# A change to a kernel

A Trainium2 kernel in Tile. Each change is traced through the code before it is run; then its result is given, and at the end why.

## The kernel

This version passes the check below. Parts that the changes do not touch are left out, as marked.

~~~python
import math
from contextlib import ExitStack
import numpy as np
import concourse.bass as bass
import concourse.tile as tile
from concourse import mybir
from concourse._compat import with_exitstack
from concourse.masks import make_identity
F32 = mybir.dt.float32
BF16 = mybir.dt.bfloat16
AF = mybir.ActivationFunctionType
ALU = mybir.AluOpType
AX = mybir.AxisListType
P = 128
D = 128
S = 1024
NB = 2
MT = S // P
NT = NB * MT
NL = 2
# ... lines 21 to 23 left out
_COLS = {}
_ROWS = {}
def _lay(table, entries):
    at = 0
# ... lines 28 to 31 left out
NCOL = _lay(
# ... lines 33 to 40 left out
NROW = _lay(
# ... lines 42 to 49 left out
_SM = {}
# ... lines 51 to 54 left out
class K:
    def col(self, name, i=0, n=P):
        at, _ = _COLS[name]
        return self.cols[:n, at + i : at + i + 1]
    def row(self, name, i=0, n=None):
        at, size = _ROWS[name]
        return self.rows[:, at + i : at + i + (n or size)]
    def sm(self, name, i=0, n=1):
        at, _ = _SM[name]
        return self.small_c[:, at + i : at + i + n]
    def big(self):
        return self.ps_big.tile([P, 1024], F32, tag="big", name=self.name("big"))
    def tr(self):
        return self.ps_tr.tile([P, 512], F32, tag="tr", name=self.name("tr"))
    def mm(self):
        return self.ps_mm.tile([P, 512], F32, tag="mm", name=self.name("mm"))
    def name(self, base):
        self.n += 1
        return f"{base}{self.n}"
def layer_norm(k, pool, src, dst, n):
    nc = k.nc
    st = pool.tile([P, n, 6], F32, tag="ln_st", name=k.name("ln_st"))
    mv = pool.tile([P, n, 2], F32, tag="ln_mv", name=k.name("ln_mv"))
    rs = pool.tile([P, n], F32, tag="ln_rs", name=k.name("ln_rs"))
    for i in range(n):
        nc.vector.bn_stats(st[:, i, :], src[:, i, :])
        nc.vector.bn_aggr(mv[:, i, :], st[:, i, :])
    nc.scalar.activation(rs, mv[:, :, 1], AF.Sqrt, bias=k.eps)
    nc.vector.reciprocal(rs, rs)
    for i in range(n):
        nc.vector.tensor_scalar(
            dst[:, i, :], src[:, i, :], mv[:, i, 0:1], rs[:, i : i + 1], ALU.subtract, ALU.mult
        )
def to_features(k, src, dst, n, g=None, b=None):
    nc = k.nc
    for j in range(0, n, 4):
        ps = k.tr()
        for i in range(4):
            nc.tensor.transpose(ps[:, i * P : (i + 1) * P], src[:, j + i, :], k.ident)
        cut = dst[:, j * P : (j + 4) * P]
        if g is None:
            nc.scalar.copy(cut, ps)
        else:
            nc.scalar.activation(cut, ps, AF.Identity, bias=b, scale=g)
# ... lines 99 to 113 left out
def norm_tiles(k, pool, src, dst, n):
    nc = k.nc
    st = pool.tile([P, n, 6], F32, tag="ln_st", name=k.name("ln_st"))
    mv = pool.tile([P, n, 2], F32, tag="ln_mv", name=k.name("ln_mv"))
    rs = pool.tile([P, n], F32, tag="ln_rs", name=k.name("ln_rs"))
    for i in range(n):
        nc.vector.bn_stats(st[:, i, :], src[:, i, :])
        nc.vector.bn_aggr(mv[:, i, :], st[:, i, :])
    nc.gpsimd.tensor_scalar(rs, mv[:, :, 1], 1e-5, None, ALU.add)
    nc.gpsimd.tensor_tensor(rs, rs, k.mhalf[:, :n], ALU.pow)
    mn = pool.tile([P, n], F32, tag="ln_mn", name=k.name("ln_mn"))
    nc.gpsimd.tensor_scalar(mn, mv[:, :, 0], -1.0, None, ALU.mult)
    for i in range(n):
        nc.gpsimd.tensor_scalar(
            dst[:, i, :], src[:, i, :], mn[:, i : i + 1], rs[:, i : i + 1], ALU.add, ALU.mult
        )
# ... lines 130 to 137 left out
class BlockA:
    def __init__(self, k, es):
        nc = k.nc
        self.k = k
        self.p1 = es.enter_context(k.tc.tile_pool(name="a1", bufs=1))
        self.p2 = es.enter_context(k.tc.tile_pool(name="a2", bufs=2))
        self.p3 = es.enter_context(k.tc.tile_pool(name="a3", bufs=3))
        p1 = self.p1
        self.b1s = p1.tile([P, 8], F32, name="b1s")
        at = _COLS["a_b1"][0]
        nc.vector.tensor_scalar(self.b1s, k.cols[:, at : at + 8], 0.851, None, ALU.mult)
        self.bks = p1.tile([P, 2], F32, name="bks")
        at = _COLS["a_bk"][0]
        nc.vector.tensor_scalar(self.bks, k.cols[:, at : at + 2], 0.125, None, ALU.mult)
        self.last = lambda: None
        self.q, self.kk, self.v = [], [], []
        for b in range(NB):
            self.q.append(p1.tile([P, S], F32, name=f"q{b}"))
            self.kk.append(p1.tile([P, S], F32, name=f"kk{b}"))
            self.v.append(p1.tile([P, MT, D], F32, name=f"v{b}"))
    def x(self, b):
        return self.k.xi[:, b * MT : (b + 1) * MT]
    def features(self, b, g, bias):
        k = self.k
        x = self.x(b)
        xn = self.p2.tile([P, MT, D], F32, tag="xn", name=k.name("xn"))
        hT = self.p2.tile([P, S], F32, tag="hT", name=k.name("hT"))
        def half(j):
# ... lines 166 to 169 left out
    def prep(self, l, b):
        k, nc = self.k, self.k.nc
        hT, steps = self.features(b, k.col("a_g1", l), k.col("a_b1n", l))
        q, kk, v = self.q[b], self.kk[b], self.v[b]
        bv = k.row("a_bv", l * D, D)[:, None, :].to_broadcast([P, 4, D])
        def keys(j):
            cut = slice(j * 512, (j + 1) * 512)
# ... lines 177 to 181 left out
        def queries(j):
            cut = slice(j * 512, (j + 1) * 512)
# ... lines 184 to 202 left out
    def core(self, l, b, st):
        k, nc = self.k, self.k.nc
        q, kk, v = self.q[b], self.kk[b], self.v[b]
        def score(qt):
            s = k.ps_a.tile([P, 2, S], F32, tag="s", name=k.name("s"))
            for j in range(2):
                for h in range(2):
                    rows = slice(h * 64, (h + 1) * 64)
                    cut = slice(j * 512, (j + 1) * 512)
# ... lines 212 to 226 left out
        def value(qt):
# ... lines 228 to 244 left out
            cut = slice(qt % 4 * P, qt % 4 * P + P)
# ... lines 246 to 251 left out
        def project(g):
# ... lines 253 to 256 left out
            for t in range(4):
                for h in range(2):
                    rows = slice(h * 64, (h + 1) * 64)
# ... lines 260 to 263 left out
            rs = self.p3.tile([P, 2, 4], F32, tag="rs", name=k.name("rs"))
# ... lines 265 to 279 left out
    def mlp(self, l, b):
# ... lines 281 to 283 left out
        hid = self.p1.tile([P, 4, S], F32, tag="hid", name=k.name("hid"))
        def up(c, j):
            i = l * 4 + c
            cut = slice(j * 512, (j + 1) * 512)
            ps = k.mm()
            nc.tensor.matmul(
                ps, k.a_w1[:, l, c * P : (c + 1) * P], hT[:, cut], start=True, stop=True
            )
            sg = self.p2.tile([P, 512], F32, tag="sg", name=k.name("sg"))
            k.table_user = nc.scalar.activation(
                sg, ps, AF.Tanh, bias=self.b1s[:, i : i + 1], scale=0.851
            ).ins
            nc.gpsimd.tensor_scalar(sg, sg, 0.5, 0.5, ALU.mult, ALU.add)
            nc.vector.scalar_tensor_tensor(
                hid[:, c, cut], ps, k.col("a_b1", i), sg, ALU.add, ALU.mult
            )
        def down(j):
            ps = k.tr()
            for i in range(4):
                m = j * 4 + i
                for c in range(4):
                    nc.tensor.matmul(
                        ps[:, i * D : (i + 1) * D], hid[:, c, m * P : (m + 1) * P],
                        k.a_w2[:, l, c, :], start=(c == 0), stop=(c == 3),
                    )
            add_tiles(k, x[:, j * 4 : j * 4 + 4], ps)
# ... lines 310 to 316 left out
def stage_a(k, later):
    nc = k.nc
    with ExitStack() as es:
# ... lines 320 to 324 left out
        units = [(l, b, {}) for l in range(NL) for b in range(NB)]
        first(0)
        l, b, st = units[0]
# ... lines 328 to 331 left out
        for i, (l, b, st) in enumerate(units):
# ... lines 333 to 338 left out
        for b in range(NB):
            cut = slice(b * MT, (b + 1) * MT)
# ... lines 341 to 355 left out
class BlockB:
    def __init__(self, k, es):
        nc = k.nc
        self.k = k
        self.p1 = es.enter_context(k.tc.tile_pool(name="b1", bufs=1))
        self.p2 = es.enter_context(k.tc.tile_pool(name="b2", bufs=2))
        self.p3 = es.enter_context(k.tc.tile_pool(name="b3", bufs=3))
        self.since, self.last = [k.table_user], None
        self.v = [[self.p1.tile([P, 8, 65], F32, name=f"v{b}{i}") for i in range(3)] for b in range(NB)]
        self.vs = [[self.p1.tile([P, 8, 65], F32, name=f"vs{b}{i}") for i in range(2)] for b in range(NB)]
        for b in range(NB):
            for t in self.v[b]:
                nc.gpsimd.memset(t[:, :, 64:], 1.0)
        self.tabs = {}
        self.preload()
# ... lines 371 to 384 left out
    def tables(self, l):
# ... lines 386 to 389 left out
        for i, n in enumerate(("b_qks", "b_qksr")):
            dst = self.p2.tile([P, MT, 2, 64], F32, tag=f"tab{i}", name=k.name("tab"))
            for j in range(2):
                sc = k.row(n, (l * 2 + j) * 64, 64)[:, None, :].to_broadcast([P, MT, 64])
# ... lines 394 to 397 left out
    def prep(self, l, b, j, st):
# ... lines 399 to 405 left out
        ps = k.tr()
        for i in range(4):
            nc.tensor.transpose(ps[:, i * P : (i + 1) * P], self.x(b)[:, j * 4 + i, :], k.ident)
        for e in range(2):
            rows = slice(e * 64, e * 64 + 64)
            nc.scalar.copy(st["hT"][rows, j * 512 + e : j * 512 + e + 512], ps[rows])
    def project(self, l, b, m, st):
# ... lines 413 to 416 left out
        for j in range(2):
            cut = slice(j * 512, (j + 1) * 512)
# ... lines 419 to 454 left out
        flat = raw.rearrange("p h d -> p (h d)")
        nc.gpsimd.tensor_tensor(flat, flat, t2.rearrange("p j h d -> p (j h d)"), ALU.add)
        st["flat", m] = flat
    def score(self, l, b, m, st):
        k, nc = self.k, self.k.nc
        flat = st.pop(("flat", m))
        qT = self.p2.tile([P, 4, P], F32, tag="qT", name=k.name("qT"))
        kT = self.p2.tile([P, 4, 192], F32, tag=f"kT{b}", name=k.name("kT"))
# ... lines 463 to 465 left out
            nc.gpsimd.tensor_copy(kT[:, :, :64], st["kT"][:, :, 128:])
        for j in range(2):
            ps = k.tr()
            for c in range(4):
                at = j * 512 + c * P
# ... lines 471 to 478 left out
        for c in range(4):
            for w in range(2):
                for e in range(2):
                    rows = slice(e * 64, (e + 1) * 64)
# ... lines 483 to 487 left out
        nc.vector.tensor_reduce(nm, s4, AX.X, ALU.max, negate=True)
# ... lines 489 to 493 left out
        flat = pr.rearrange("p h t -> p (h t)")
# ... lines 495 to 521 left out
        ps = k.tr()
# ... lines 523 to 526 left out
        ps = k.mm()
# ... lines 528 to 533 left out
    def mlp(self, l, b, j, st):
        k, nc = self.k, self.k.nc
        x = self.x(b)
        t = slice(j * 4, j * 4 + 4)
        ps = k.tr()[:, :256].rearrange("p (i d) -> p i d", d=64)
# ... lines 539 to 549 left out
        nc.scalar.copy(xs[:, :, 64:], ps)
        norm_tiles(k, self.p3, xs, xs, 4)
        h2 = self.p2.tile([P, 512], F32, tag="h2", name=k.name("h2"))
        to_features(k, xs, h2, 4, k.col("b_g", l), k.col("b_b", l))
        b2 = k.row("b_b2", l * D, D)[:, None, :].to_broadcast([P, 4, D])
        nc.gpsimd.tensor_tensor(x[:, t], x[:, t], b2, ALU.add)
        hid = self.p1.tile([P, 3, 512], F32, tag="hid", name=k.name("hid"))
        gelus = []
        for c, (c0, cw) in enumerate(CH):
            ag = (k.mm(), k.tr())
# ... lines 560 to 565 left out
            ins = nc.scalar.activation(
                gl[:cw], ag[1][:cw], AF.Gelu, bias=k.col("b_b1g", l * 3 + c, cw)
            ).ins
            self.after(ins, [self.last] + self.since)
            gelus.append(ins)
            nc.vector.scalar_tensor_tensor(
                hid[:cw, c, :], ag[0][:cw], k.col("b_b1a", l * 3 + c, cw), gl[:cw], ALU.add, ALU.mult
# ... lines 573 to 575 left out
        ps = k.mm()
        for i in range(4):
            for c, (c0, cw) in enumerate(CH):
                nc.tensor.matmul(
                    ps[:, i * D : (i + 1) * D], hid[:cw, c, i * P : (i + 1) * P], k.b_w2[:cw, l, c, :],
# ... lines 581 to 583 left out
    def ticks(self, b):
        k, nc = self.k, self.k.nc
        sts = [{}, {}]
        n = NL * MT
        out = []
        for g in range(n + 4):
            def tick(g=g):
                for at, group in ((g - 2, self.mix), (g - 1, self.score), (g, self.project)):
                    if 0 <= at < n:
                        group(at // MT, b, at % MT, sts[at // MT])
                at = g - 3
                if at >= 0 and at % 4 == 3:
                    l, j = at // MT, at % MT // 4
# ... lines 597 to 599 left out
                    else:
                        cut = slice(b * MT + j * 4, b * MT + j * 4 + 4)
                        nc.gpsimd.tensor_tensor(k.xo[:, cut], k.xo[:, cut], k.xi[:, cut], ALU.add)
            out.append(tick)
        return [lambda j=j: self.prep(0, b, j, sts[0]) for j in range(2)], out
def stage_b(k):
    with ExitStack() as es:
        bl = BlockB(k, es)
        (p0, t0), (p1, t1) = bl.ticks(0), bl.ticks(1)
        for f in p0 + p1:
            f()
        lag = 2
        for i in range(len(t0) + lag):
            if i < len(t0):
                t0[i]()
            if i >= lag:
                t1[i - lag]()
def load_c(k, w, I):
    nc = k.nc
    k.c_qkv = w.tile([P, 384], F32, name="c_qkv")
    k.c_rq = w.tile([P, 32], F32, name="c_rq")
    k.c_rkv = w.tile([P, 64], F32, name="c_rkv")
    k.c_rout = w.tile([32, D], F32, name="c_rout")
    k.c_out = w.tile([P, D], F32, name="c_out")
    nc.sync.dma_start(k.c_qkv, I["L1_attn_qkv_w"])
    nc.sync.dma_start(k.c_rq, I["L1_attn_rq_w"])
# ... lines 626 to 634 stand in the diff
            if i < len(t0):
# ... lines 636 to 645 stand in the diff
        self.p6 = es.enter_context(k.tc.tile_pool(name="c6", bufs=5))
    def steps(self, b):
        st = {}
        out = [lambda j=j: self.prep(b, j, st) for j in range(2)]
        out.append(lambda: self.latent_keys(b, st))
        last = None
        for m in range(MT):
            for slot in range(4):
                def both(m=m, slot=slot, last=last):
                    if last:
                        self.turn(b, *last, st)
                    self.score(b, m, slot, st)
                out.append(both)
                last = (m, slot)
            def end(m=m, last=last):
                self.turn(b, *last, st)
                self.values(b, m, st)
            out.append(end)
            last = None
            if m % 2:
# ... lines 666 to 671 stand in the diff
        t = slice(b * MT + j * 4, b * MT + j * 4 + 4)
# ... lines 673 to 679 stand in the diff
            st["local"], st["remote"] = new([P, MT, D], "local"), new([P, MT, D], "remote")
        x = k.xo[:, t]
        xn = self.p2.tile([P, 4, D], F32, tag="xn", name=k.name("xn"))
        norm_tiles(k, self.p3, x, xn, 4)
        nc.gpsimd.tensor_tensor(x, x, k.row("c_out")[:, None, :].to_broadcast([P, 4, D]), ALU.add)
        xT = st["xT"]
        to_features(k, xn, xT[:, cut], 4)
        for dst, wt, n, bias in (
            (st["qT"], k.c_qkv[:, :D], P, k.col("c_bq")),
            (st["kT"], k.c_qkv[:, D : 2 * D], P, k.col("c_bk")),
            (st["rqT"], k.c_rq, 32, k.col("c_rq", 0, 32)),
        ):
            ps = k.mm()
            nc.tensor.matmul(ps[:n], wt, xT[:, cut], start=True, stop=True)
            nc.scalar.activation(dst[:, cut], ps[:n], AF.Identity, bias=bias)
        ps = k.mm()
        for i in range(4):
            m = j * 4 + i
            nc.tensor.matmul(
                ps[:, i * D : (i + 1) * D], xT[:, m * P : (m + 1) * P], k.c_qkv[:, 2 * D :],
                start=True, stop=True,
            )
        for i in range(4):
            nc.vector.tensor_tensor(
                st["v"][:, j * 4 + i, :144].rearrange("p (h d) -> p h d", d=9)[:, :, :8],
                ps[:, i * D : (i + 1) * D].rearrange("p (h d) -> p h d", d=8),
                k.row("c_bv").rearrange("p (h d) -> p h d", d=8), ALU.add,
            )
    def latent_keys(self, b, st):
        k, nc = self.k, self.k.nc
        pooled = self.p2.tile([P, 2, 64], F32, tag="pooled", name=k.name("pooled"))
        nc.vector.tensor_reduce(
            pooled[:, 0, :], st["xT"].rearrange("p (c t) -> p c t", t=16), AX.X, ALU.add
# ... lines 713 to 715 left out
        ps = k.mm()
        nc.tensor.matmul(ps[:32, :64], k.c_rkv[:, :32], pooled[:, 0, :], start=True, stop=True)
        rk = self.p2.tile([32, 64], F32, tag="rk", name=k.name("rk"))
        nc.scalar.activation(rk, ps[:32, :64], AF.Identity, bias=k.col("c_rk", 0, 32))
        rkd = self.p2.tile([32, 4, 64], F32, tag="rkd", name=k.name("rkd"))
        for h in range(4):
            nc.vector.tensor_scalar(rkd[:, h, :], rk, k.sm("hm4", h)[:32], None, ALU.mult)
        ps = k.mm()
# ... lines 724 to 729 left out
        rb = k.row("c_rv").rearrange("p (c e d) -> p c e d", c=2, e=2)
        for e in range(2):
            rows = slice(e * 64, (e + 1) * 64)
            nc.vector.memset(rvd[rows, :, e, 8:], 1.0)
            nc.vector.tensor_tensor(
                rvd[rows, :, e, :8], rv[rows, :, e, :], rb[rows, :, e, :], ALU.add
            )
        st["rkd"], st["rvd"] = rkd, rvd
    def score(self, b, m, slot, st):
        k, nc = self.k, self.k.nc
        half, ip = slot // 2, slot % 2
        w = P if m == 0 else 2 * P
        lo = max(m - 1, 0)
        if slot == 0:
            qm = self.p2.tile([P, 4, P], F32, tag="qm", name=k.name("qm"))
            nc.gpsimd.tensor_tensor(
                qm, st["qT"][:, None, m * P : (m + 1) * P].to_broadcast([P, 4, P]),
                k.sm("hm4", 0, 4)[:, :, None].to_broadcast([P, 4, P]), ALU.mult,
            )
            st["qm"] = qm
        s = k.big().rearrange("p (g i t) -> p g i t", g=2, t=256)
# ... lines 751 to 753 left out
        for i in range(2):
            for g in range(2):
                rows = slice((2 * half + g) * 32, (2 * half + g) * 32 + 32)
                nc.tensor.matmul(
                    s[:, g, i, :w], st["qm"][rows, 2 * ip + i, :],
                    st["kT"][rows, lo * P : lo * P + w], start=False, stop=(i == 1),
# ... lines 760 to 762 left out
        nc.vector.tensor_reduce(nm, s, AX.X, ALU.max, negate=True)
        pr = self.p3.tile([P, 4, 256], F32, tag="pr", name=k.name("pr"))
        nc.vector.tensor_tensor(
            pr[:, :, :w], s, nm[:, :, None].to_broadcast([P, 4, w]), ALU.add
        )
        nc.scalar.activation(pr[:, :, :w], pr[:, :, :w], AF.Exp, scale=self.SCALE)
        st["pr", slot] = pr
    def turn(self, b, m, slot, st):
        k, nc = self.k, self.k.nc
        pr = st.pop(("pr", slot))
        nk = 1 if m == 0 else 2
        pT = self.p6.tile([P, 2, 4, P], F32, tag="pT", name=k.name("pT"))
        for t in range(nk):
            ps = k.tr()
            for c in range(4):
                nc.tensor.transpose(
                    ps[:, c * P : (c + 1) * P], pr[:, c, t * P : (t + 1) * P], k.ident
                )
            nc.scalar.copy(pT[:, t].rearrange("p c q -> p (c q)"), ps)
        st["pT", slot] = pT
    def values(self, b, m, st):
# ... lines 784 to 786 left out
        o = k.mm()
# ... lines 788 to 798 left out
        nc.scalar.copy(oT, o)
        ps = k.tr()
        for slot in range(4):
            cut = slice(slot * P, (slot + 1) * P)
            nc.tensor.transpose(ps[:, cut], oT[:, cut], k.ident)
        t3 = ps.rearrange("p (h r) -> p h r", r=32)
        sums = self.p3.tile([P, 16], F32, tag="sums", name=k.name("sums"))
        nc.vector.reciprocal(sums, t3[:, :, 8])
        if m == 0:
            nc.vector.tensor_scalar(sums, sums, k.sm("r1"), None, ALU.mult)
        nc.vector.tensor_tensor(
            st["local"][:, m, :].rearrange("p (h d) -> p h d", d=8), t3[:, :, :8],
            sums[:, :, None].to_broadcast([P, 16, 8]), ALU.mult,
        )
    def latent(self, b, m, st):
        k, nc = self.k, self.k.nc
        s = k.mm()
        for u in range(2):
            cut = s[:, u * 256 : (u + 1) * 256]
            nc.tensor.matmul(cut, k.identb, k.mask_l[:, m + u, :], start=True, stop=False)
            nc.tensor.matmul(
                cut, st["rqT"][:, (m + u) * P : (m + u + 1) * P],
# ... lines 821 to 824 left out
        nc.vector.tensor_reduce(nm, s, AX.X, ALU.max, negate=True)
        pr = self.p2.tile([P, 8, 64], F32, tag="prl", name=k.name("prl"))
        nc.vector.tensor_tensor(pr, s, nm[:, :, None].to_broadcast([P, 8, 64]), ALU.add)
        flat = pr.rearrange("p h t -> p (h t)")
        nc.scalar.activation(flat, flat, AF.Exp, scale=self.SCALE)
        ps = k.tr()
        for c in range(4):
            nc.tensor.transpose(ps[:, c * P : (c + 1) * P], flat[:, c * P : (c + 1) * P], k.ident)
        pT = self.p2.tile([P, 512], F32, tag="pTl", name=k.name("pTl"))
        nc.scalar.copy(pT, ps)
        o = k.mm()
# ... lines 836 to 842 left out
        nc.vector.reciprocal(sums, o[:, :, 8])
        if m == 0:
            nc.vector.tensor_scalar(sums[:, :4], sums[:, :4], k.sm("r16"), None, ALU.mult)
        lat = self.p2.tile([P, 64], F32, tag="lat", name=k.name("lat"))
        nc.vector.tensor_tensor(
            lat.rearrange("p (h d) -> p h d", d=8), o[:, :, :8],
            sums[:, :, None].to_broadcast([P, 8, 8]), ALU.mult,
        )
        lt = k.tr()
        for u in range(2):
            nc.tensor.transpose(lt[:32, u * P : (u + 1) * P], lat[:, u * 32 : u * 32 + 32], k.ident)
        latT = self.p2.tile([32, 256], F32, tag="latT", name=k.name("latT"))
        nc.scalar.copy(latT, lt[:32, :256])
        ps = k.mm()
        for u in range(2):
            nc.tensor.matmul(
                ps[:, u * D : (u + 1) * D], latT[:, u * P : (u + 1) * P], k.c_rout,
                start=True, stop=True,
            )
        nc.vector.tensor_tensor(
            st["remote"][:, m : m + 2, :], ps[:, :256].rearrange("p (i d) -> p i d", d=D),
            k.row("c_rout")[:, None, :].to_broadcast([P, 2, D]), ALU.add,
        )
    def gate(self, b, j, st):
        k, nc = self.k, self.k.nc
        t = slice(j * 4, j * 4 + 4)
# ... lines 869 to 875 stand in the diff
            )
            nc.vector.tensor_reduce(gs[:, i, :], pw, AX.X, ALU.add)
        g = gs[:, 0, :]
        nc.vector.tensor_tensor(g, g, gs[:, 1, :], ALU.add)
        nc.scalar.activation(g, g, AF.Tanh, scale=0.5)
        nc.gpsimd.tensor_scalar(g, g, 0.5, 0.5, ALU.mult, ALU.add)
        nc.gpsimd.tensor_tensor(local, local, remote, ALU.subtract)
        l3 = local.rearrange("p m (h d) -> p (m h) d", d=8)
        nc.gpsimd.tensor_tensor(l3, l3, g[:, :, None].to_broadcast([P, 64, 8]), ALU.mult)
        nc.gpsimd.tensor_tensor(local, local, remote, ALU.add)
        mT = self.p2.tile([P, 512], F32, tag="mT", name=k.name("mT"))
        to_features(k, local, mT, 4)
        ps = k.mm()
        for i in range(4):
            nc.tensor.matmul(
                ps[:, i * D : (i + 1) * D], mT[:, i * P : (i + 1) * P], k.c_out, start=True, stop=True
            )
        add_tiles(k, k.xo[:, b * MT + j * 4 : b * MT + j * 4 + 4], ps)
def load_d(k, w, I):
    nc = k.nc
    k.d_wr = w.tile([P, 64], F32, name="d_wr")
    k.d_up = w.tile([P, 2048], F32, name="d_up")
    k.d_gate = w.tile([P, 2048], F32, name="d_gate")
    k.d_down = w.tile([P, 16, D], F32, name="d_down")
    k.d_bdown = w.tile([P, 2, D], F32, name="d_bdown")
    nc.scalar.dma_start(k.d_wr, I["L1_ffn_Wr"])
    nc.scalar.dma_start(k.d_up, I["L1_ffn_Wup"])
    nc.scalar.dma_start(k.d_gate, I["L1_ffn_Wgate"])
    nc.scalar.dma_start(k.d_down, I["L1_ffn_Wdown"].rearrange("(c p) o -> p c o", p=P))
    nc.gpsimd.memset(k.d_bdown, 0.0)
    for h in range(2):
        nc.scalar.dma_start(k.d_bdown[h * 64 : (h + 1) * 64, h, :], I["L1_ffn_bdown"])
    k.d_sel = w.tile([P, 8, P], F32, name="d_sel")
    nc.scalar.dma_start(k.d_sel.rearrange("p c r -> p (c r)"), I["c_sel"])
    k.d_one = w.tile([P, 1], F32, name="d_one")
    nc.gpsimd.memset(k.d_one, 1.0)
def sort_pass(k, src, dst, kk, j, flip):
    nc = k.nc
    s, d = (t.rearrange("p (b h i) -> p b h i", h=2, i=j) for t in (src, dst))
# ... lines 915 to 1048 stand in the diff
    za, zb = zb, za
    j = 512
    while j >= 64:
        sort_pass(k, za, zb, 1024, j, False)
        za, zb = zb, za
        j //= 2
    nc.vector.tensor_scalar(zb, za, k.sm("sgn"), None, ALU.mult)
    z3 = zb.rearrange("p (c t) -> p c t", t=64)
    gs = new([P, 16], "gs")
    gm = new([P, 16], "gm")
    nc.vector.tensor_reduce(gs, z3, AX.X, ALU.add)
    every = new([P, 2048], "every")
    for j in range(4):
        ps = k.tr()
        for i in range(4):
            c = j * 4 + i
            nc.tensor.transpose(ps[:, i * P : (i + 1) * P], gs[:, c : c + 1].to_broadcast([P, P]), k.ident)
        nc.scalar.copy(every[:, j * 512 : (j + 1) * 512], ps)
    nc.vector.tensor_reduce(gm, z3, AX.X, ALU.min)
    junk = zab.rearrange("p a t -> p (a t)")
    n = new([P, 1], "n")
    above = new([P, 1], "above")
    piv = new([P, 1], "piv")
    pick = new([P, 16], "pick")
    step = 8
    nc.vector.memset(n, 8.0)
    for step in (8, 4, 2, 1, 0):
        nc.vector.scalar_tensor_tensor(
            pick, k.sm("lrank", 0, 16), n, gs, ALU.is_equal, ALU.mult, accum_out=piv
        )
        nc.vector.tensor_scalar(junk, every, piv, None, ALU.is_gt, ALU.add, accum_out=above)
        if step:
            nxt = step // 2 if step > 1 else 1
            nc.vector.tensor_scalar(above, above, 511.5, float(step), ALU.is_gt, ALU.mult)
            nc.vector.scalar_tensor_tensor(n, n, float(nxt), above, ALU.add, ALU.subtract)
        else:
            nc.vector.tensor_scalar(above, above, 511.5, None, ALU.is_gt)
            nc.vector.tensor_tensor(n, n, above, ALU.subtract)
    low = new([P, 1], "low")
    nc.vector.scalar_tensor_tensor(
        pick, k.sm("lrank", 0, 16), n, gs, ALU.is_equal, ALU.mult, accum_out=piv
# ... lines 1090 to 1092 left out
    ps = k.tr()
    nc.tensor.transpose(ps[:, :P], piv.to_broadcast([P, P]), k.ident)
    nc.vector.tensor_reduce(low, ps[:, :P], AX.X, ALU.min)
    gt = new([P, 16], "gt")
    eq = new([P, 16], "eq")
    cnt = new([P, 2], "cnt")
    one = new([P, 16], "one")
    nc.vector.memset(one, 1.0)
    nc.vector.tensor_scalar(gt, gs, low, None, ALU.is_gt, ALU.add, accum_out=cnt[:, 0:1])
    nc.vector.tensor_scalar(eq, gs, low, None, ALU.is_equal, ALU.add, accum_out=cnt[:, 1:2])
    ps = k.mm()
# ... lines 1104 to 1106 left out
    cs = new([P, 34], "cs")
    nc.vector.tensor_copy(cs, ps[:, :34])
    inc = new([P, 16], "inc")
    nc.vector.tensor_tensor_scan(inc, one, cs[:, 18:34], 0.0, ALU.mult, ALU.add)
    nc.vector.scalar_tensor_tensor(inc, inc, k.sm("sgn"), cs[:, 2:18], ALU.mult, ALU.add)
    nc.vector.scalar_tensor_tensor(inc, cs[:, 18:34], k.sm("h0n"), inc, ALU.mult, ALU.add)
    tot = new([P, 2], "tot")
    nc.vector.tensor_scalar(tot[:, 0:1], cs[:, 1:2], k.sm("h1"), None, ALU.mult)
    nc.vector.tensor_scalar(inc, inc, tot[:, 0:1], None, ALU.add)
    nc.vector.tensor_scalar(tot[:, 1:2], cs[:, 0:1], -1.0, 512.0, ALU.mult, ALU.add)
    nc.vector.scalar_tensor_tensor(eq, inc, tot[:, 1:2], eq, ALU.is_le, ALU.mult)
    nc.vector.scalar_tensor_tensor(gt, gt, 1.0, eq, ALU.mult, ALU.add, accum_out=cnt[:, 0:1])
    ps = k.mm()
    nc.tensor.matmul(ps[:, :1], k.mat["pair"], cnt[:, 0:1], start=True, stop=True)
    num = new([P, 1], "num")
    nc.vector.tensor_copy(num, ps[:, :1])
    thr = new([P, 1], "thr")
    nc.vector.scalar_tensor_tensor(
        eq, k.sm("rank", 0, 16), num, gm, ALU.is_equal, ALU.mult, accum_out=thr
    )
    ps = k.tr()
    nc.tensor.transpose(ps[:, :P], thr.to_broadcast([P, P]), k.ident)
    none = new([P, 1], "none")
    nc.vector.tensor_scalar(none, num, 0.0, 9.0, ALU.is_equal, ALU.mult)
    v = new([P, 1], "v")
    both = new([P, P], "both")
# ... lines 1133 to 1136 left out
    gtt, eqt, cum = zab[:, 0, :], zab[:, 1, :], every[:, :S]
    ones_s = every[:, S:]
    nc.vector.tensor_scalar(gtt, sT, v, None, ALU.is_gt, ALU.add, accum_out=cnt[:, 0:1])
    nc.vector.tensor_scalar(eqt, sT, v, None, ALU.is_equal, ALU.add, accum_out=cnt[:, 1:2])
    ps = k.mm()
    nc.tensor.matmul(ps[:, 0:1], k.mat["pair"], cnt[:, 0:1], start=True, stop=True)
    nc.tensor.matmul(ps[:, 1:2], k.mat["prev"], cnt[:, 1:2], start=True, stop=True)
    got = new([P, 2], "got")
# ... lines 1145 to 1147 left out
    room = new([P, 1], "room")
    nc.vector.scalar_tensor_tensor(room, num, 64.0, got[:, 0:1], ALU.mult, ALU.subtract)
    nc.vector.tensor_tensor(room, room, got[:, 1:2], ALU.subtract)
    nc.vector.scalar_tensor_tensor(eqt, cum, room, eqt, ALU.is_le, ALU.mult)
    nc.vector.tensor_tensor(gtt, gtt, eqt, ALU.add)
    nc.vector.tensor_tensor(sT, sT, gtt, ALU.mult)
    return sT
def setup(k, ctx, tc, I):
    nc = tc.nc
    k.nc, k.tc, k.n = nc, tc, 0
    k.wpool = ctx.enter_context(tc.tile_pool(name="w", bufs=1))
    k.ps_tr = ctx.enter_context(tc.tile_pool(name="ps_tr", bufs=2, space=bass.MemoryType.PSUM))
# ... lines 1160 to 1166 stand in the diff
    k.cols = w.tile([P, NCOL], F32, name="cols")
    nc.scalar.dma_start(k.cols, I["cols"])
    k.rows = w.tile([P, NROW], F32, name="rows")
    nc.scalar.dma_start(k.rows, I["rows"].partition_broadcast(P))
    k.ident = w.tile([P, P], F32, name="ident")
    make_identity(nc, k.ident)
    k.identb = w.tile([P, P], BF16, name="identb")
    nc.vector.tensor_copy(k.identb, k.ident)
    k.eps = w.tile([P, 1], F32, name="eps")
    nc.gpsimd.memset(k.eps, 1e-5)
    k.mhalf = w.tile([P, 2 * MT], F32, name="mhalf")
    nc.gpsimd.memset(k.mhalf, -0.5)
def constants(k, tmp, I):
    nc = k.nc
    w = k.wpool
    k.small_c = w.tile([P, NSM], F32, name="small_c")
    nc.sync.dma_start(k.small_c, I["c_small"])
    mats = w.tile([P, len(MATS), P], F32, name="mats")
    nc.sync.dma_start(mats, I["c_mats"].rearrange("n k m -> k n m"))
# ... lines 1186 to 1193 stand in the diff
    def masks():
        at = 0
        for t, n, rep in ((k.mask_b, P, 4), (k.mask_b0, P, 4), (k.mask_c, 256, 2), (k.mask_c0, P, 2)):
            dst = t if len(t.shape) == 3 else t.rearrange("p (r n) -> p r n", n=n)
            nc.gpsimd.tensor_copy(dst, mk[:, None, at : at + n].to_broadcast([P, rep, n]))
            at += n
        src = mk[:, at : at + 512].rearrange("p (m t) -> p m t", t=64)
        dst = k.mask_l.rearrange("p m (h t) -> p m h t", t=64)
        for h in range(4):
            nc.gpsimd.tensor_copy(dst[:, :, h, :], src)
    return masks
@with_exitstack
def tile_kernel(ctx: ExitStack, tc: tile.TileContext, I, out):
    k = K()
    setup(k, ctx, tc, I)
    with tc.tile_pool(name="wb", bufs=1) as wb:
        with tc.tile_pool(name="wa", bufs=1) as wa:
# ... lines 1211 to 1216 stand in the diff
        stage_b(k)
# ... lines 1218 to 1225 stand in the diff
    rad = ((f(1.0) + np.arange(S, dtype=f))[:, None] * freqs * f(math.pi)).astype(np.float64)
    cos, sin = np.cos(rad).astype(f), np.sin(rad).astype(f)
    sinu_s, sinu_c = np.tile(cos, (1, 2)), np.tile(sin, (1, 2))
    sign = np.where(np.arange(32) % 2 == 0, f(-1.0), f(1.0))
    rot = np.ones((2, 64, S), f)
    rot[:, :32, :] = (sinu_c + sign * sinu_s).T[None]
    rot = rot.reshape(P, S)
    half = np.arange(0, 64, 2, dtype=f)
    inv = (f(1.0) / np.power(f(10000.0), half / f(64.0))).astype(f)
    t = np.arange(S, dtype=f)
    fr = (t[:, None] * inv[None, :]).astype(np.float64)
    base = (half + f(0.4 * 64)) / f(1.4 * 64)
    power = (t - f(S // 2)) / f(32.0)
    sc = np.power(base[None, :], power[:, None]).astype(f)
    cos, sin = np.cos(fr).astype(f), np.sin(fr).astype(f)
    tab = np.empty((S, 4, 64), f)
    for j, a, b in ((0, cos * sc, sin * sc), (1, cos / sc, sin / sc)):
# ... lines 1243 to 1262 left out
    tile_i = np.arange(MT)[None, :, None]
# ... lines 1264 to 1281 left out
def layout(inputs):
    f = np.float32
    g = {n: np.asarray(v) for n, v in inputs.items()}
    def col(a):
        c = np.zeros((P, a.shape[0]), f)
        c[: a.shape[1]] = a.T
        return c
# ... lines 1289 to 1298 left out
    cols = {
# ... lines 1300 to 1306 left out
        "d_bup": g["L1_ffn_bup"].reshape(16, P), "d_bgate": g["L1_ffn_bgate"].reshape(16, P),
    }
    qks = np.stack([g["L0_ffn_q_scale"], g["L0_ffn_k_scale"]], 1)
    rows = {
# ... lines 1311 to 1313 left out
        "d_br": g["L1_ffn_br"],
# ... lines 1315 to 1347 left out
~~~

## The check

Each version is built for the chip and then run in the instruction-level simulator with its race detector on. The run must end, and the outputs must be finite and agree with the reference within bounds. A version can fail by a data race, a semaphore race, a deadlock, NaN or inf, wrong values, a read of memory that it has not written, or a refusal by the build. The simulator fills memory that was never written with NaN and refuses most reads of bytes that still belong to an earlier tile. Tile gives a tile its slot at its first write; tiles of one tag take their slots in the order in which the code first writes them, while other ready work may be reordered; a deadlock over slots is found when the kernel is built. The race detector takes semaphore waits and drains, with what follows from them, as order. Queue order serves between TensorE's matmuls and transposes, except in the row-tile case below; on another engine it does not order a compute instruction's write after an earlier compute instruction's read, whatever the distance. It also counts as data races, when nothing orders them, two engines on one PSUM bank and 32-partition quadrant, reads included; two matmuls from different row tiles of one tiling mode into one bank and quadrant; and two Pool instructions in which different Q7 cores both read or both write the same 16 partitions, the cores being counted from each operand's start partition. A wait on an engine's compute instruction covers its earlier compute instructions. Most reads of SBUF or PSUM bytes last written under another tensor's name are refused, padding included.

## Change 1, to the kernel above

~~~diff
--- before.py
+++ after.py
@@ -626,9 +626,9 @@
     nc.sync.dma_start(k.c_rkv, I["L1_attn_rkv_w"])
     nc.sync.dma_start(k.c_rout, I["L1_attn_rout_w"])
     nc.sync.dma_start(k.c_out, I["L1_attn_out_w"])
-def stage_c(k):
+def stage_c(k, front):
     with ExitStack() as es:
-        bl = BlockC(k, es)
+        bl = BlockC(k, es, front)
         t0, t1 = bl.steps(0), bl.steps(1)
         lag = 14
         for i in range(len(t0) + lag):
@@ -636,10 +636,13 @@
                 t0[i]()
             if i >= lag:
                 t1[i - lag]()
+            for f in front.todo[:2]:
+                f()
+            del front.todo[:2]
 class BlockC:
     SCALE = 1.0 / math.sqrt(8.0)
-    def __init__(self, k, es):
-        self.k = k
+    def __init__(self, k, es, front):
+        self.k, self.front = k, front
         self.p1 = es.enter_context(k.tc.tile_pool(name="c1", bufs=1))
         self.p2 = es.enter_context(k.tc.tile_pool(name="c2", bufs=2))
         self.p3 = es.enter_context(k.tc.tile_pool(name="c3", bufs=3))
@@ -666,6 +669,9 @@
                 out.append(lambda m=m: self.latent(b, m - 1, st))
             if m % 4 == 3:
                 out.append(lambda m=m: self.gate(b, m // 4, st))
+                out.append(lambda m=m: self.front.tiles(b, m // 4))
+                if b == NB - 1:
+                    out.append(lambda m=m: self.front.turn(m // 4))
         return out
     def prep(self, b, j, st):
         k, nc = self.k, self.k.nc
@@ -673,7 +679,8 @@
         cut = slice(j * 512, (j + 1) * 512)
         new = lambda shape, name: self.p2.tile(shape, F32, tag=name, name=k.name(name))
         if j == 0:
-            st["xT"], st["qT"], st["kT"] = new([P, S], "xT"), new([P, S], "qT"), new([P, S], "kT")
+            st["xT"] = self.p1.tile([P, S], F32, tag="xT", name=k.name("xT"))
+            st["qT"], st["kT"] = new([P, S], "qT"), new([P, S], "kT")
             st["rqT"] = new([32, S], "rqT")
             st["v"] = new([P, MT, 168], "v")
             nc.gpsimd.memset(st["v"], 1.0)
@@ -869,7 +876,7 @@
         local, remote = st["local"][:, t], st["remote"][:, t]
         gs = self.p2.tile([P, 2, 64], F32, tag="gs", name=k.name("gs"))
         for i, (a, wn) in enumerate(((local, "c_gl"), (remote, "c_gr"))):
-            pw = self.p2.tile([P, 64, 8], F32, tag="pw", name=k.name("pw"))
+            pw = self.p1.tile([P, 64, 8], F32, tag="pw", name=k.name("pw"))
             nc.gpsimd.tensor_tensor(
                 pw, a.rearrange("p m (h d) -> p (m h) d", d=8),
                 k.row(wn)[:, None, :].to_broadcast([P, 64, 8]), ALU.mult,
@@ -915,134 +922,156 @@
     far = s[:, :, 1, ::-1] if flip else s[:, :, 1, :]
     nc.vector.tensor_tensor(d[:, :, 0, :], s[:, :, 0, :], far, ALU.max)
     nc.vector.tensor_tensor(d[:, :, 1, :], s[:, :, 0, :], far, ALU.min)
-def stage_d(k, out):
+class Front:
+    def __init__(self, k, w):
+        self.k, self.w, self.todo = k, w, []
+        self.xT = w.tile([P, NB * S], F32, name="xTd")
+        self.sc = w.tile([P, MT, 2, 64], F32, name="sc")
+        self.sT = w.tile([P, S], F32, name="r_sT")
+        self.zab = w.tile([P, 2, S], F32, name="r_zab")
+    def tiles(self, b, j):
+        k, nc, w = self.k, self.k.nc, self.w
+        t = slice(b * MT + j * 4, b * MT + j * 4 + 4)
+        xn = w.tile([P, 4, D], F32, tag="xnd", name=k.name("xn"))
+        norm_tiles(k, w, k.xo[:, t], xn, 4)
+        cut = self.xT[:, b * S + j * 512 : b * S + (j + 1) * 512]
+        to_features(k, xn, cut, 4)
+        ps = k.mm()
+        for i in range(4):
+            nc.tensor.matmul(
+                ps[:, i * 64 : i * 64 + 64], cut[:, i * P : (i + 1) * P], k.d_wr, start=True, stop=True
+            )
+        br = k.row("d_br")[:, None, :].to_broadcast([P, 4, 64])
+        sc = self.sc[:, j * 4 : j * 4 + 4, b, :]
+        red = w.tile([P, 4], F32, tag="red", name=k.name("red"))
+        wide = red[:, :, None].to_broadcast([P, 4, 64])
+        nc.vector.tensor_tensor(sc, ps[:, :256].rearrange("p (m e) -> p m e", e=64), br, ALU.add)
+        nc.vector.tensor_reduce(red, sc, AX.X, ALU.max)
+        nc.vector.tensor_tensor(sc, sc, wide, ALU.subtract)
+        nc.scalar.activation(sc, sc, AF.Exp)
+        nc.vector.tensor_reduce(red, sc, AX.X, ALU.add)
+        nc.vector.reciprocal(red, red)
+        nc.vector.tensor_tensor(sc, sc, wide, ALU.mult)
+    def turn(self, j):
+        k, nc = self.k, self.k.nc
+        ps = k.tr()
+        for i in range(4):
+            nc.tensor.transpose(
+                ps[:, i * P : (i + 1) * P], self.sc[:, j * 4 + i].rearrange("p h e -> p (h e)"), k.ident
+            )
+        cut = slice(j * 512, (j + 1) * 512)
+        nc.scalar.copy(self.sT[:, cut], ps)
+        za, zb = self.zab[:, 0, cut], self.zab[:, 1, cut]
+        nc.vector.tensor_scalar(za, ps, k.sm("sgn"), None, ALU.mult)
+        kk = 2
+        while kk <= 512:
+            d = kk // 2
+            while d >= 1:
+                self.todo.append(
+                    lambda za=za, zb=zb, kk=kk, d=d: sort_pass(k, za, zb, kk, d, d == kk // 2)
+                )
+                za, zb = zb, za
+                d //= 2
+            kk *= 2
+def stage_d(k, out, front):
     nc = k.nc
     with ExitStack() as es:
         p1 = es.enter_context(k.tc.tile_pool(name="d1", bufs=1))
         p2 = es.enter_context(k.tc.tile_pool(name="d2", bufs=2))
-        ph = es.enter_context(k.tc.tile_pool(name="dh", bufs=21))
-        xT = p1.tile([P, NB * S], F32, name="xT")
-        sc = p1.tile([P, MT, 2, 64], F32, name="sc")
-        br = k.row("d_br")[:, None, :].to_broadcast([P, MT, 64])
-        for b in range(NB):
-            xn = p2.tile([P, MT, D], F32, tag="xn", bufs=1, name=k.name("xn"))
-            layer_norm(k, p2, k.xo[:, b * MT : (b + 1) * MT], xn, MT)
-            to_features(k, xn, xT[:, b * S : (b + 1) * S], MT)
+        slots = 28
+        ph = es.enter_context(k.tc.tile_pool(name="dh", bufs=slots))
+        xT = front.xT
+        fs = route(k, p1, front)
+        hid = {}
+        def up(tp, h, c):
+            cut = slice((tp + 2 * h) * 512, (tp + 2 * h + 1) * 512)
+            hd = hid[tp, h, c] = ph.tile([P, 2, 512], F32, tag="hid", name=k.name("hid"))
+            ua = k.big()
+            for e in range(2):
+                rows = slice((c + 8 * e) * P, (c + 8 * e + 1) * P)
+                ps = ua[:, e * 512 : (e + 1) * 512]
+                nc.tensor.matmul(ps, k.d_up[:, rows], xT[:, cut], start=True, stop=True)
+                nc.scalar.activation(hd[:, e, :], ps, AF.Silu, bias=k.col("d_bup", c + 8 * e))
+        def gate(tp, h, c):
+            cut = slice((tp + 2 * h) * 512, (tp + 2 * h + 1) * 512)
+            hd = hid[tp, h, c]
+            ga = k.big()
+            for e in range(2):
+                rows = slice((c + 8 * e) * P, (c + 8 * e + 1) * P)
+                ps = ga[:, e * 512 : (e + 1) * 512]
+                nc.tensor.matmul(ps, k.d_gate[:, rows], xT[:, cut], start=True, stop=True)
+                nc.vector.scalar_tensor_tensor(
+                    hd[:, e, :], ps, k.col("d_bgate", c + 8 * e), hd[:, e, :], ALU.add, ALU.mult
+                )
+        def weigh(tp, h, c):
+            hd = hid[tp, h, c].rearrange("p e t -> p (e t)")
+            fb = k.big()
+            for e in range(2):
+                rows = slice(h * 64 + e * 32, h * 64 + e * 32 + 32)
+                nc.tensor.matmul(
+                    fb[:, e * 512 : (e + 1) * 512], k.d_sel[rows, c, :],
+                    fs[rows, tp * 512 : (tp + 1) * 512], start=True, stop=True,
+                )
+            nc.vector.tensor_tensor(hd, hd, fb, ALU.mult)
+        def down(tp, h):
+            t = tp + 2 * h
+            at = tp * 512
+            half = slice(h * 64, h * 64 + 64)
             ps = k.mm()
-            for m in range(MT):
-                at = b * S + m * P
+            for i in range(4):
+                cols = slice(i * P, (i + 1) * P)
+                for c in range(16):
+                    nc.tensor.matmul(
+                        ps[:, cols], hid[tp, h, c % 8][:, c // 8, cols], k.d_down[:, c, :],
+                        start=(c == 0), stop=False,
+                    )
                 nc.tensor.matmul(
-                    ps[:, m * 64 : m * 64 + 64], xT[:, at : at + P], k.d_wr, start=True, stop=True
+                    ps[:, cols], fs[:, at + i * P : at + (i + 1) * P], k.d_bdown[:, h, :],
+                    start=False, stop=True,
                 )
-            nc.vector.tensor_tensor(
-                sc[:, :, b, :], ps.rearrange("p (m e) -> p m e", e=64), br, ALU.add
-            )
-        fs = route(k, p1, sc)
-        for tp in range(2):
-            hid = {}
+            tot = k.tr()
+            for i in range(4):
+                nc.tensor.matmul(
+                    tot[:, i : i + 1], fs[half, at + i * P : at + (i + 1) * P], k.d_one[half, :],
+                    start=True, stop=True,
+                )
+            rs = p2.tile([P, 4], F32, tag="rs", name=k.name("rs"))
+            nc.vector.tensor_scalar(rs, tot[:, :4], 1e-6, None, ALU.add)
+            nc.vector.reciprocal(rs, rs)
+            x = k.xo[:, t * 4 : t * 4 + 4]
+            for i in range(4):
+                nc.vector.scalar_tensor_tensor(
+                    x[:, i, :], ps[:, i * P : (i + 1) * P], rs[:, i : i + 1], x[:, i, :],
+                    ALU.mult, ALU.add,
+                )
+            nc.sync.dma_start(out[t * 512 : (t + 1) * 512, :].rearrange("(i p) d -> p i d", p=P), x)
+        parts = [(tp, h) for tp in range(2) for h in range(NB)]
+        units = [(tp, h, c) for tp, h in parts for c in range(8)]
+        for u in units[:slots]:
+            up(*u)
+        for u in units[:slots]:
+            gate(*u)
+        for tp, h in parts:
             for c in range(8):
-                for h in range(2):
-                    t = tp + 2 * h
-                    cut = slice(t * 512, (t + 1) * 512)
-                    hd = ph.tile([P, 2, 512], F32, tag="hid", name=k.name("hid"))
-                    hid[h, c] = hd
-                    ua = k.big()
-                    for e in range(2):
-                        rows = slice((c + 8 * e) * P, (c + 8 * e + 1) * P)
-                        up = ua[:, e * 512 : (e + 1) * 512]
-                        nc.tensor.matmul(up, k.d_up[:, rows], xT[:, cut], start=True, stop=True)
-                        nc.scalar.activation(hd[:, e, :], up, AF.Silu, bias=k.col("d_bup", c + 8 * e))
-            for c in range(8):
-                for h in range(2):
-                    t = tp + 2 * h
-                    cut = slice(t * 512, (t + 1) * 512)
-                    hd = hid[h, c]
-                    ga = k.big()
-                    for e in range(2):
-                        rows = slice((c + 8 * e) * P, (c + 8 * e + 1) * P)
-                        g = ga[:, e * 512 : (e + 1) * 512]
-                        bias = k.col("d_bgate", c + 8 * e)
-                        nc.tensor.matmul(g, k.d_gate[:, rows], xT[:, cut], start=True, stop=True)
-                        if tp == 0 or (2 * c + e) % 3 == 0:
-                            nc.vector.scalar_tensor_tensor(
-                                hd[:, e, :], g, bias, hd[:, e, :], ALU.add, ALU.mult
-                            )
-                        else:
-                            gt = p2.tile([P, 512], F32, tag="gate", name=k.name("gate"))
-                            nc.scalar.activation(gt, g, AF.Identity, bias=bias)
-                            nc.gpsimd.tensor_tensor(hd[:, e, :], hd[:, e, :], gt, ALU.mult)
-            for c in range(8):
-                for h in range(2):
-                    hd = hid[h, c]
-                    fb = k.big()
-                    for e in range(2):
-                        rows = slice(h * 64 + e * 32, h * 64 + e * 32 + 32)
-                        nc.tensor.matmul(
-                            fb[:, e * 512 : (e + 1) * 512], k.d_sel[rows, c, :],
-                            fs[rows, tp * 512 : (tp + 1) * 512], start=True, stop=True,
-                        )
-                    nc.vector.tensor_tensor(hd.rearrange("p e t -> p (e t)"), hd.rearrange("p e t -> p (e t)"), fb, ALU.mult)
-            for h in range(2):
-                t = tp + 2 * h
-                at = tp * 512
-                half = slice(h * 64, h * 64 + 64)
-                ps = k.mm()
-                for i in range(4):
-                    cols = slice(i * P, (i + 1) * P)
-                    for c in range(16):
-                        nc.tensor.matmul(
-                            ps[:, cols], hid[h, c % 8][:, c // 8, cols], k.d_down[:, c, :],
-                            start=(c == 0), stop=False,
-                        )
-                    nc.tensor.matmul(
-                        ps[:, cols], fs[:, at + i * P : at + (i + 1) * P], k.d_bdown[:, h, :],
-                        start=False, stop=True,
-                    )
-                tot = k.tr()
-                for i in range(4):
-                    nc.tensor.matmul(
-                        tot[:, i : i + 1], fs[half, at + i * P : at + (i + 1) * P], k.d_one[half, :],
-                        start=True, stop=True,
-                    )
-                rs = p2.tile([P, 4], F32, tag="rs", name=k.name("rs"))
-                nc.vector.tensor_scalar(rs, tot[:, :4], 1e-6, None, ALU.add)
-                nc.vector.reciprocal(rs, rs)
-                x = k.xo[:, t * 4 : t * 4 + 4]
-                for i in range(4):
-                    nc.vector.scalar_tensor_tensor(
-                        x[:, i, :], ps[:, i * P : (i + 1) * P], rs[:, i : i + 1], x[:, i, :],
-                        ALU.mult, ALU.add,
-                    )
-                nc.sync.dma_start(out[t * 512 : (t + 1) * 512, :].rearrange("(i p) d -> p i d", p=P), x)
-def route(k, p1, sc):
+                weigh(tp, h, c)
+            down(tp, h)
+            if (tp, h) == parts[0]:
+                for u in units[slots:]:
+                    up(*u)
+                for u in units[slots:]:
+                    gate(*u)
+def route(k, p1, front):
     nc = k.nc
     new = lambda shape, name: p1.tile(shape, F32, name=f"r_{name}")
-    flat = sc.rearrange("p m h e -> p (m h) e")
-    red = new([P, NT], "red")
-    nc.vector.tensor_reduce(red, flat, AX.X, ALU.max)
-    nc.vector.tensor_tensor(flat, flat, red[:, :, None].to_broadcast([P, NT, 64]), ALU.subtract)
-    nc.scalar.activation(flat, flat, AF.Exp)
-    nc.vector.tensor_reduce(red, flat, AX.X, ALU.add)
-    nc.vector.reciprocal(red, red)
-    nc.vector.tensor_tensor(flat, flat, red[:, :, None].to_broadcast([P, NT, 64]), ALU.mult)
-    sT = new([P, S], "sT")
-    zab = new([P, 2, S], "zab")
-    za, zb = zab[:, 0, :], zab[:, 1, :]
-    for j in range(2):
-        ps = k.tr()
-        for i in range(4):
-            nc.tensor.transpose(ps[:, i * P : (i + 1) * P], sc[:, j * 4 + i].rearrange("p h e -> p (h e)"), k.ident)
-        cut = slice(j * 512, (j + 1) * 512)
-        nc.scalar.copy(sT[:, cut], ps)
-        nc.vector.tensor_scalar(za[:, cut], ps, k.sm("sgn"), None, ALU.mult)
-    kk = 2
-    while kk <= 1024:
-        j = kk // 2
-        while j >= 1:
-            sort_pass(k, za, zb, kk, j, j == kk // 2)
-            za, zb = zb, za
-            j //= 2
-        kk *= 2
+    sT, zab = front.sT, front.zab
+    for f in front.todo:
+        f()
+    za, zb = zab[:, 1, :], zab[:, 0, :]
+    j = 512
+    while j >= 1:
+        sort_pass(k, za, zb, 1024, j, j == 512)
+        za, zb = zb, za
+        j //= 2
     nc.sync.dma_start(zb[:64, :], za[64:, :])
     nc.scalar.dma_start(zb[64:, :], za[:64, :])
     nc.vector.scalar_tensor_tensor(zb, zb, -1.0, za, ALU.mult, ALU.max)
@@ -1160,7 +1189,6 @@
     k.ps_mm = ctx.enter_context(tc.tile_pool(name="ps_mm", bufs=2, space=bass.MemoryType.PSUM))
     w = k.wpool
     k.xo = w.tile([P, NT, D], F32, name="xo")
-    k.xi = w.tile([P, NT, D], F32, name="xi")
     xv = I["x"].rearrange("(i p) d -> p i d", p=P)
     for b in range(NB):
         nc.sync.dma_start(k.xo[:, b * MT : (b + 1) * MT], xv[:, b * MT : (b + 1) * MT])
@@ -1186,8 +1214,6 @@
     k.mat = {n: mats[:, i, :] for i, n in enumerate(MATS)}
     mk = tmp.tile([P, 1152], F32, name="mk")
     nc.sync.dma_start(mk, I["c_masks"])
-    k.mask_b = w.tile([P, 512], BF16, name="mask_b")
-    k.mask_b0 = w.tile([P, 512], BF16, name="mask_b0")
     k.mask_c = w.tile([P, 2, 256], BF16, name="mask_c")
     k.mask_c0 = w.tile([P, 2, P], BF16, name="mask_c0")
     k.mask_l = w.tile([P, MT, 256], BF16, name="mask_l")
@@ -1211,6 +1237,9 @@
             load_a(k, wa, I)
             masks = constants(k, wa, I)
             load_b(k, wb, I)
+            k.xi = wb.tile([P, NT, D], F32, name="xi")
+            k.mask_b = wb.tile([P, 512], BF16, name="mask_b")
+            k.mask_b0 = wb.tile([P, 512], BF16, name="mask_b0")
             with tc.tile_pool(name="ps_a", bufs=1, space=bass.MemoryType.PSUM) as k.ps_a:
                 stage_a(k, masks)
         k.ps_big = ctx.enter_context(tc.tile_pool(name="ps_big", bufs=2, space=bass.MemoryType.PSUM))
@@ -1218,8 +1247,9 @@
     with tc.tile_pool(name="wcd", bufs=1) as wcd:
         load_c(k, wcd, I)
         load_d(k, wcd, I)
-        stage_c(k)
-        stage_d(k, out)
+        front = Front(k, wcd)
+        stage_c(k, front)
+        stage_d(k, out, front)
 def shape_constants():
     f = np.float32
     freqs = np.power(f(2.0), np.linspace(0.0, math.log2(5.0), 16).astype(f)).astype(f)
~~~

### Trace

1. Hunks in order.
 - `stage_c`/`BlockC` take `front`; two `front.todo` entries run per trip.
 - `steps` gains `front.tiles` after each `gate`, and for `b == NB - 1` also `front.turn`.
 - `prep`: tag `xT` moves to `p1` (one slot). `gate`: tag `pw` moves to `p1`.
 - `Front` in `wcd`: `xTd`, `sc`, `r_sT`, `r_zab`, tags `xnd`, `red`, `ln_*`; PSUM tags `tr`, `mm`.
 - `stage_d`: `hid` gets 28 slots, new order of `up`/`gate`/`weigh`/`down`. `route` runs the rest of `todo`, then a 1024 merge.
 - `k.xi`, `mask_b`, `mask_b0` move from `w` to `wb`.

2. Moved names. `masks()` reads `k.mask_b` only when called; `stage_a(k, masks)` is called after the three new `wb` lines. `stage_b(k)`, whose ticks read `k.xi`, stands inside the `wb` block. The printed stage C and D lines use `k.xo`, `mask_l` and no `xi`. The first writer of `xi` is in omitted lines; whether `load_a` or `load_b` touches it cannot be seen.

3. One slot for `xT`: can unit 1 write it while unit 0 still needs it? Unit 0 reads it in `prep` (steps 0, 1) and `latent_keys` (step 2). Unit 1's `prep` is traced at i = 14. The printed later steps do not read `st["xT"]`, so Tile's release comes first. `pw` is written, reduced, then written again; with one slot the second write waits for the reduce. Both close.

4. Sort arithmetic. `turn` queues kk = 2, 4, ..., 512: 1 + 2 + ... + 9 = 45 passes per half, each lambda binding `za`, `zb`, `kk`, `d` as defaults. 45 is odd, so a half ends in `zab[:, 1, cut]`. `route` starts with `za, zb = zab[:, 1, :], zab[:, 0, :]` and makes 10 passes, ending with `za` in plane 1. Before, 55 passes also ended there. The flip belongs to `j == 512` and sorts are descending throughout, so the merge is right if both halves were filled.

5. `tiles` operands. `gate(b, j)` ends with `add_tiles` on the same four `xo` tiles, and `tiles(b, j)` follows it in the list. Softmax per four tiles equals the old one over all, since the maximum is per row of 64. `red` is rewritten after the subtraction that reads it; Tile orders that. `ps[:, :256]` is exactly the four written 64-column pieces. Legal engines: Pool sees SBUF only.

6. Does every new step run? Count the lists, since the loop is `for i in range(len(t0) + lag)` with `t1[i - lag]()`.
 - Common: 2 `prep` + 1 `latent_keys` = 3; 8 values of m at 4 `both` + 1 `end` = 40; 4 `latent`; 2 `gate`. Old length 49 for both units, so the old bound 49 + 14 = 63 reached t1[48], the last.
 - New t0 adds `tiles` at m = 3 and m = 7: 51.
 - New t1 adds those two and, by `if b == NB - 1:`, `turn` twice: 53.
 - The bound is 51 + 14 = 65, last i = 64, last t1 index 50.

7. What are t1[51] and t1[52]? Indices for unit 1: m = 0 at 3–7; m = 1 at 8–12, latent 13; m = 2 at 14–18; m = 3 at 19–23, latent 24, gate 25, tiles 26, turn 27; m = 4 at 28–32; m = 5 at 33–37, latent 38; m = 6 at 39–43; m = 7 at 44–48, latent 49, gate 50, tiles 51, turn 52. The last executed step is `gate(1, 1)`. `front.tiles(1, 1)` and `front.turn(1)` are never called. Could another place call them? `stage_d` and `route` only read `front.xT`, `front.sT`, `front.zab` and run `front.todo`; nothing else calls either method.

8. Consequences. Never written: `xTd` columns 1536–2047, `sc[:, 4:8, 1, :]`, `sT[:, 512:]`, and columns 512–1023 of both `zab` planes. `todo` receives only half 0's 45 passes. At i = 41 `turn(0)` runs and two passes go per trip from i = 41 through 64: 24 trips, 48 places, so the 45 are done and `todo` is empty in `route`.
 First consumer: `sort_pass(k, za, zb, 1024, 512, True)` reads `s[:, :, 1, ::-1]`, which is `zab[:, 1, 512:1024]`. No write under the name `r_zab` ever reached those bytes. They are either bytes of an earlier tile (the `wb` region was released before `wcd` opened) or NaN filling. The read is refused or uninitialised. Independently, `up(0, 0, c)` reads `xT[:, 0:512]`, which is written; `up(1, 1, c)` would read the missing columns 1536–2047.

9. Slots of `pT` (5), as a possible earlier deadlock in the build. The two units now shift: at i = 46 unit 0 is in its fourth `both` (m = 7) with three `pT` tiles and unit 1 in `end` (m = 4) with four, seven against five. In the old code i = 21 already asked for six: unit 0 two, unit 1 four. The count therefore overstates the need: the readers of slots 0–2 in `values` need not depend on the fourth turn, so ready work can free them early. The reader lines 784–798 are left out, so this stays a lesser possibility.

10. `hid` slots: 28 units fill, `gate` follows, part 0's 8 are released after its `down`, and only then are 4 more written. No cycle. `weigh` puts its two row tiles in two different banks of `big`, and slot reuse goes through the VectorE read.

11. Space. Stage C gains 24576 bytes of fixed `Front` tiles and about 2 KiB of `xnd`, and loses 10240 from `w` and 6144 from the pools. Stage D gains 7 × 4096 in `dh` and loses the moved and dropped tiles. `NROW`, `NCOL`, `NSM` and several tiles are not printed, so no total can be formed. The Trainium skill's SBUF page puts the usable room at about 208 KiB per partition, and a refusal stays possible but unshown.

12. Weighing. The missing last two steps of unit 1 follow from printed lines on every schedule; deadlock and lack of space are only possible. Forecast: the version fails when the 1024 merge reads the second half of `r_zab`, which nothing wrote under that name.

Verdict before the run: it reads memory that it has not written, or goes out of bounds (chance of passing: 3 in 100).

### Result

The version read memory that it had not written, or went out of bounds.

~~~text
RuntimeError: Attempt to read data for sbuf tensor r_zab_7555 (id: 995) accessed memory that's potentially conflicting with
  - v12_3035 (line 364, id: 387)
  - vs00_3036 (line 365, id: 388)
~~~

## Trying a fix

Steps 6 to 8 found it: `stage_c` bounds its trips by `len(t0) + lag` = 65, while unit 1 has 53 steps, so `tiles(1, 1)` and `turn(1)` never run. The message's `r_zab_7555` is `Front.zab`, its unwritten half lying over stage B's `v12_3035` and `vs00_3036`.

~~~diff
--- before.py
+++ after.py
@@ -632,5 +632,5 @@
         t0, t1 = bl.steps(0), bl.steps(1)
         lag = 14
-        for i in range(len(t0) + lag):
+        for i in range(len(t1) + lag):
             if i < len(t0):
                 t0[i]()
~~~

The bound becomes 53 + 14 = 67, so i = 65 and 66 run `tiles(1, 1)` and `turn(1)`, and the guard on `len(t0)` still holds. Two of the second half's 45 passes run in the last trip and 43 in `route`, before the 1024 merge. The build already accepted slots and space for nearly the same code. What remains is a race or wrong value in stage D, hidden so far behind the refused read. Chance of passing: 88 in 100.

The patched version passed the check.

The pass confirms that the build accepts the slots and the space, and that with both calls run the 1024 merge gives right values in the simulator; the patched version was not run on a chip. The patch cures the fault and adds no order between instructions. It gives up nothing of the change. The like loop in `stage_b` needs no mending, since its two lists have equal lengths.

## Why change 1 failed

The rule that decides, a refusal to read bytes last written under another tensor's name, comes from the check and the message. The message names no instruction; by the printed code the read is the merge's first, since every earlier read of the sort planes stays in columns 0 to 511. Before the change both unit lists had 49 steps, and `route` filled both halves itself.

By the code a chip would be harmed too (not run): it would sort leftover values.

The trace in hindsight. Step 6 decided it, with steps 7 and 8 for the lost calls and the refused read.

Step 8: "(the `wb` region was released before `wcd` opened)" is true of the release, but it does not give the source of the bytes: the message names BlockB tiles, which are allocated in `b1`, not `wb`.

The doubts of step 9 (`pT` slots) and step 11 (space) are settled: the changed version reached the simulator and the patched version passed, so both build without deadlock and fit. Step 9 rested on left-out reader lines and step 11 on unprinted sizes. Step 2 left the first writer of `xi` unseen, and the pass closes that for the check.

To carry over. When steps are added to lists driven by a shared lagged loop, recount each length and check that the loop bound reaches the last entry of every list, its lag included.
